# A change to a kernel

A Trainium2 kernel in raw Bass. Each change is traced through the code before it is run; then its result is given, and at the end why.

## The inputs

The reference program's inputs, by name, type and shape:

~~~text
x: float32 [6250, 256]
src: int32 [106250]
dst: int32 [106250]
L0_gnn_W_gcn: float32 [256, 64]
L0_gnn_b_gcn: float32 [64]
L0_gnn_W_out: float32 [64, 256]
L0_gnn_b_out: float32 [256]
L0_mix_w_qkv: float32 [256, 768]
L0_mix_b_qkv: float32 [768]
L0_mix_kln_g: float32 [32]
L0_mix_kln_b: float32 [32]
L0_mix_vln_g: float32 [32]
L0_mix_vln_b: float32 [32]
L0_mix_w1: float32 [256, 256]
L0_mix_b1: float32 [256]
L0_mix_w2: float32 [256, 256]
L0_mix_b2: float32 [256]
L0_ffn_Wr: float32 [256, 8]
L0_ffn_br: float32 [8]
L0_ffn_W1: float32 [8, 256, 256]
L0_ffn_b1: float32 [8, 256]
L0_ffn_g1: float32 [8, 256]
L0_ffn_be1: float32 [8, 256]
L0_ffn_m1: float32 [8, 256]
L0_ffn_v1: float32 [8, 256]
L0_ffn_W2: float32 [8, 256, 256]
L0_ffn_b2: float32 [8, 256]
L0_ffn_g2: float32 [8, 256]
L0_ffn_be2: float32 [8, 256]
L0_ffn_m2: float32 [8, 256]
L0_ffn_v2: float32 [8, 256]
L0_ffn_Wo: float32 [8, 256, 256]
L0_ffn_bo: float32 [8, 256]
L1_gnn_W: float32 [256, 256]
L1_gnn_att_src: float32 [8, 32]
L1_gnn_att_dst: float32 [8, 32]
L1_gnn_bias: float32 [256]
L1_mix_w_qkv: float32 [256, 1536]
L1_mix_w_out: float32 [512, 256]
L1_mix_b_out: float32 [256]
L1_ffn_W_gat: float32 [256, 16]
L1_ffn_att_src: float32 [4, 4]
L1_ffn_att_dst: float32 [4, 4]
L1_ffn_b_gat: float32 [16]
L1_ffn_ln_gamma: float32 [16]
L1_ffn_ln_beta: float32 [16]
L1_ffn_W1: float32 [4, 256, 512]
L1_ffn_b1: float32 [4, 512]
L1_ffn_W2: float32 [4, 512, 256]
L1_ffn_b2: float32 [4, 256]
L1_ffn_edge_index: int32 [2, 131072]
~~~

## The kernel

This version passes the check below. Parts that the changes do not touch are left out, as marked.

~~~python
import math
from contextlib import ExitStack
import concourse.bass as bass
from concourse import mybir
F32 = mybir.dt.float32
BF16 = mybir.dt.bfloat16
I32 = mybir.dt.int32
U32 = mybir.dt.uint32
ALU = mybir.AluOpType
ACT = mybir.ActivationFunctionType
AXX = mybir.AxisListType.X
ENG = mybir.EngineType
P = 128
N = 6250
D = 256
C = D // P
W = -(-N // P)
NP = W * P
TPI = 7
ITER = W // TPI
TOK = TPI * P
HALF = TOK // 2
assert W % TPI == 0 and HALF <= 512
HEADS = 8
# ... lines 25 to 31 left out
GROW = GH * GC + GH
E0, E1 = 8, 4
HID1 = 512
FH, FC = 4, 4
# ... lines 36 to 62 left out
    def sb(self, name, shape, dt=F32):
        return self.ctx.enter_context(self.nc.sbuf_tensor(f"{self.tag}_{name}", shape, dt, side=self.side))
    def ps(self, name, shape, dt=F32):
        return self.ctx.enter_context(self.nc.psum_tensor(f"{self.tag}_{name}", shape, dt))
    def sem(self, name):
        self.sems.append(self.nc.alloc_semaphore(f"{self.tag}_{name}"))
        return self.sems[-1]
class Steps:
    def __init__(self, eng, sem, start=0):
        self.eng, self.sem, self.n = eng, sem, start
# ... lines 73 to 104 left out
class Norm:
    def __init__(self, f, R, sets=1, small=False):
        self.R, self.sets = R, sets
        self.stats = f.sb("stats", [P, TPI, 6])
        self.mv = f.sb("mv", [P, TPI, 2])
        self.var = f.sb("var", [P, TPI])
        self.std = f.sb("std", [P, TPI])
        self.rstd = f.sb("rstd", [P, TPI])
        if not small:
            self.xn = f.sb("xn", [P, TPI, D])
            self.xt = f.sb("xt", [P, sets * TPI, C, P])
        self.pt = f.ps("pt", [P, 2, 512])
        self.s_stat, self.s_mv, self.s_var, self.s_std, self.s_rstd = (
            f.sem(n) for n in ("stat", "mv", "var", "std", "rstd"))
        self.s_seen = f.sem("seen")
        self.s_xn, self.s_tp, self.s_xt, self.s_xr = (f.sem(n) for n in ("xn", "tp", "xt", "xr"))
# ... lines 121 to 124 left out
    def tile_statistics(self, v, i, j):
        v.bn_stats(self.stats[:, j], xtile(self.R, TPI * i + j)).then_inc(self.s_stat, 1)
    def aggregate(self, v, i):
        v.wait_ge(self.s_stat, TPI * i + TPI)
        v.sem_inc(self.s_seen, 1)
        for j in range(TPI):
            v.bn_aggr(self.mv[:, j], self.stats[:, j]).then_inc(self.s_mv, 1)
        v.wait_ge(self.s_mv, TPI * i + TPI)
        v.tensor_scalar(self.var[:, :], self.mv[:, :, 1], LN_EPS, None, ALU.add).then_inc(self.s_var, 1)
    def normalise(self, v, i):
        R = self.R
        v.wait_ge(self.s_std, i + 1)
        v.reciprocal(self.rstd[:, :], self.std[:, :]).then_inc(self.s_rstd, 1)
        v.wait_ge(self.s_rstd, i + 1)
        v.wait_ge(self.s_tp, TPI * i)
        for j in range(TPI):
            v.tensor_scalar(self.xn[:, j], xtile(R, TPI * i + j), self.mv[:, j, 0:1], self.rstd[:, j:j + 1],
                            ALU.subtract, ALU.mult).then_inc(self.s_xn, 1)
# ... lines 143 to 147 left out
    def scalar_root(self, a, i):
        a.wait_ge(self.s_var, i + 1)
        a.activation(self.std[:, :], self.var[:, :], ACT.Sqrt).then_inc(self.s_std, 1)
    def place(self, i, j):
        return j if self.sets == 1 else TPI * (i % self.sets) + j
    def scalar_copy(self, a, i, j, keep=None):
        a.wait_ge(self.s_tp, TPI * i + j + 1)
        src = self.pt[:, j % 2, 0:C * P].rearrange("p (c t) -> p c t", c=C)
        if keep is None:
            a.activation(self.xt[:, self.place(i, j)], src, ACT.Copy).then_inc(self.s_xt, 1)
            a.sem_inc(self.s_xr, 1)
            return
        a.activation(self.xt[:, self.place(i, j)], src, ACT.Copy).then_inc(self.s_xt, 1)
        place = self.R.XT[:, :, :].rearrange("p c (w t) -> p c w t", t=P)[:, :, bass.ds(keep, 1), :]
        a.activation(place.rearrange("p c a t -> p c (a t)"), src, ACT.Copy).then_inc(self.s_xr, 1)
    def tensor(self, t, i, j):
        t.wait_ge(self.s_xn, TPI * i + j + 1)
# ... lines 165 to 167 left out
        mm.then_inc(self.s_tp, 1)
# ... lines 169 to 193 left out
class Prelude:
# ... lines 195 to 198 left out
    KV = 2 * HEADS * HC0
# ... lines 200 to 204 left out
    def store(cls, R, lo, n):
        return R.XT[:, :, :].rearrange("p c n -> p (c n)")[:, lo:lo + n]
# ... lines 207 to 209 left out
    def __init__(self, f, nc, R, A):
        self.nc, self.R, self.A = nc, R, A
        self.GROUPS = Stage1.first()
        self.wkv = self.weights(R)
        at = C * self.KV
# ... lines 215 to 230 left out
        self.std = f.sb("std", [P, 2, 2 * HEADS])
# ... lines 232 to 240 left out
        self.s_xt = [f.sem(f"xt{k}") for k in range(self.XTB)]
        self.s_c, self.s_kvp, self.s_kc, self.s_sq, self.s_red, self.s_var, self.s_std, self.s_k1, self.s_kv = (
            f.sem(n) for n in ("c", "kvp", "kc", "sq", "red", "var", "std", "k1", "kv"))
# ... lines 244 to 293 left out
        R = self.R
# ... lines 295 to 331 left out
    def scalar(self, a):
        R = self.R
        def taken(n):
# ... lines 335 to 341 left out
            a.activation(kc[:, self.HALFKV:self.KROW].rearrange("p (b e) -> p b e", e=self.VCOL)[:, :, 0:P],
                         src[:, self.HALFKV:self.KV].rearrange("p (b e) -> p b e", e=P), ACT.Copy).then_inc(self.s_kc, 1)
# ... lines 344 to 346 left out
        def root(n):
            a.wait_ge(self.s_var, n + 1)
            a.activation(self.std[:, n % 2], self.ssum[:, n % 2], ACT.Sqrt).then_inc(self.s_std, 1)
# ... lines 350 to 357 left out
    def vector(self, v):
        R = self.R
# ... lines 360 to 377 left out
        def variance(n):
            v.wait_ge(self.s_sq, n + 1)
            if n >= 2:
                v.wait_ge(self.s_std, n - 1)
# ... lines 382 to 385 left out
        def weigh(n):
            v.wait_ge(self.s_std, n + 1)
# ... lines 388 to 434 left out
class Front:
# ... lines 436 to 439 left out
    J = -(-GSLOTS // P)
    TILE_AT = HALVES - W
    COUNT_AT, KEYS_AT, RANKS_AT, PLACES_AT, SLOTS_AT, SPLIT_AT = 34, 36, 38, 40, 42, 50
    def __init__(self, f, nc, R, A):
        self.nc, self.R, self.A = nc, R, A
        J = self.J
        assert self.HALVES * self.BAT == GB and self.TILE_AT >= 1
        self.nm = Norm(f, R, self.SETS, small=True)
        self.wkv = Prelude.weights(R)
        at = C * Prelude.KV
        self.nm.xn = Prelude.store(R, at, TPI * D).rearrange("p (j d) -> p j d", j=TPI)
        at += TPI * D
        self.nm.xt = Prelude.store(R, at, self.SETS * TPI * C * P).rearrange("p (j c t) -> p j c t", j=self.SETS * TPI, c=C)
# ... lines 453 to 459 left out
        self.lo = f.sb("lo", [P, GB], BF16)
        self.hi = f.sb("hi", [P, GB], BF16)
# ... lines 462 to 469 left out
        self.std = f.sb("dstd", [P, W])
        self.wext = f.sb("wext", [P, C, GCN])
# ... lines 472 to 500 left out
        self.pext = f.ps("pext", [P, 2, 512])
# ... lines 502 to 509 left out
        self.s_w, self.s_kv, self.s_ep, self.s_ec, self.s_tab, self.s_xa = (
            f.sem(n) for n in ("w", "kv", "ep", "ec", "tab", "xa"))
        self.s_out = [f.sem(f"out{k}") for k in range(self.TABS)]
        self.s_xd = [f.sem(f"xd{j}") for j in range(self.SETS * TPI)]
# ... lines 514 to 526 left out
    def sync(self, s):
        A, R, nm = self.A, self.R, self.nm
        s.dma_start(self.di[:, :], A.gdst_t).then_inc(self.s_loaded, 16)
        s.dma_start(self.si[:, :], A.gsrc_t).then_inc(self.s_loaded, 16)
        for i in range(ITER):
            lo, hi = TPI * i, min(TPI * (i + 1), W - 1)
            s.dma_start(R.X[:, lo:hi, :], A.x[lo * P:hi * P, :].rearrange("(t p) d -> p t d", p=P)).then_inc(self.s_x[i], 16)
            if i == 1:
                s.dma_start(self.wext[:, :, :], rows(A.gcn_w)).then_inc(self.s_w, 16)
# ... lines 536 to 539 left out
        for n in range(W):
            i, j = divmod(n, TPI)
            s.wait_ge(nm.s_xt, n + 1)
            s.dma_start(R.xtd[n:n + 1, :, :].rearrange("a p d -> p (a d)"),
                        nm.xt[:, nm.place(i, j)].rearrange("p c t -> p (c t)")).then_inc(self.s_xd[nm.place(i, j)], 16)
# ... lines 545 to 551 left out
        for i in range(ITER):
            s.wait_ge(self.s_tab, i + 1)
            s.dma_start(R.tab0[i * TOK:(i + 1) * TOK, :].rearrange("(t p) d -> p t d", p=P), self.tabt[:, i % self.TABS])\
                .then_inc(self.s_out[i % self.TABS], 16)
        s.wait_ge(self.s_rout, 16)
        s.wait_ge(self.s_wout, 32)
        for k in range(self.TABS):
            s.wait_ge(self.s_out[k], 16 * ((ITER + self.TABS - 1 - k) // self.TABS))
        for k in range(self.SETS):
            for j in range(TPI):
                s.wait_ge(self.s_xd[nm.place(k, j)], 16 * ((ITER + self.SETS - 1 - k) // self.SETS))
    def pool(self, g):
        R, nm = self.R, self.nm
# ... lines 565 to 570 left out
    def tensor(self, t):
        R, nm = self.R, self.nm
# ... lines 573 to 578 left out
        def tile(n):
# ... lines 580 to 584 left out
            if n >= 2:
                t.wait_ge(self.s_ec, n - 1)
# ... lines 587 to 589 left out
            mm.then_inc(self.s_ep, 1)
# ... lines 591 to 618 left out
    def scalar(self, a):
        R, nm = self.R, self.nm
# ... lines 621 to 628 left out
        def taken(n):
            a.wait_ge(self.s_ep, n + 1)
            a.activation(self.xw[:, n, :], self.pext[:, n % 2, 0:GCN], ACT.Copy).then_inc(self.s_ec, 1)
        def normalise(i, j):
            if i >= ITER:
                return
            n = TPI * i + j
            a.wait_ge(nm.s_rstd, i + 1)
            if i:
                a.wait_ge(nm.s_tp, n - TPI + 1)
            a.activation(nm.xn[:, j], R.X[:, n, :], ACT.Identity, bias=R.less[:, n:n + 1],
                         scale=nm.rstd[:, j:j + 1]).then_inc(nm.s_xn, 1)
# ... lines 641 to 645 left out
        for n in range(W):
            i, j = divmod(n, TPI)
            if i >= self.SETS:
                a.wait_ge(self.s_ep, TPI * (i - self.SETS) + j + 1)
                a.wait_ge(self.s_xd[nm.place(i, j)], 16 * (i // self.SETS))
# ... lines 651 to 663 left out
        a.activation(self.std[:, :], self.std[:, :], ACT.Sqrt).then_inc(self.s_rooted, 1)
        def cast(i, k):
            if 0 <= i < ITER:
                x = self.xw[:, TPI * i:TPI * (i + 1), :]
                if k == 0:
                    a.wait_ge(self.s_scaled, i + 1)
                    if i >= self.TABS:
                        a.wait_ge(self.s_out[i % self.TABS], 16 * (i // self.TABS))
# ... lines 672 to 678 left out
    def vector(self, v):
        R, nm, J, last = self.R, self.nm, self.J, W - 1
# ... lines 681 to 695 left out
        def rates(i):
            v.wait_ge(nm.s_std, i + 1)
            v.wait_ge(nm.s_xn, TPI * i)
            st.then(v.reciprocal(nm.rstd[:, :], nm.std[:, :]))
            st.then(v.tensor_scalar(R.more[:, TPI * i:TPI * (i + 1)], nm.rstd[:, :], 1.0, None, ALU.add))
            v.scalar_tensor_tensor(R.less[:, TPI * i:TPI * (i + 1)], nm.mv[:, :, 0], -1.0, nm.rstd[:, :], ALU.mult, ALU.mult)\
                .then_inc(nm.s_rstd, 1)
# ... lines 703 to 794 left out
        def cut(i, k):
            if 0 <= i < ITER:
# ... lines 797 to 799 left out
                if k == 0:
                    v.tensor_tensor(x, x, part[0], ALU.subtract).then_inc(self.s_less, 1)
                else:
                    v.tensor_tensor(part[2], x, part[1], ALU.subtract).then_inc(self.s_tab, 1)
# ... lines 804 to 812 left out
        st.then(v.tensor_copy(self.lo[:, :], self.part[:, :]))
        st.then(v.tensor_scalar(self.part[:, :], self.si[:, :], 7, None, ALU.arith_shift_right))
        st.then(v.tensor_copy(self.hi[:, :], self.part[:, :]))
# ... lines 816 to 845 left out
        st.then(v.tensor_scalar(self.std[:, :], self.deg[:, 0:W], 1.0, None, ALU.max))
# ... lines 847 to 850 left out
        st.then(v.reciprocal(R.nsrc[:, :], self.std[:, :]))
        v.wait_ge(self.s_ec, W)
# ... lines 853 to 910 left out
def xtile(R, n):
    return R.X[:, bass.ds(n, 1), :].rearrange("p a d -> p (a d)")
class RouterSort:
    LOG, FREE = 17, 10
    SUB = [(k, b) for k in range(1, LOG + 1) for b in range(k - 1, -1, -1)]
    FIRST = FREE * (FREE + 1) // 2
    PIECE = 8
    UNIT1 = 1 + -(-FIRST // PIECE)
    COUNT0 = UNIT1 + 3 * (LOG - FREE)
    COUNTS = 8
    TOTAL = COUNT0 + (W - 1) // COUNTS
    KEEP = TOTAL + 2
    def __init__(self, f, nc, R, A):
        self.nc, self.R, self.A = nc, R, A
# ... lines 925 to 931 left out
        self.s_rec, self.s_part, self.s_step, self.s_piece, self.s_back, self.s_cnt, self.s_out = (
            f.sem(n) for n in ("srec", "spart", "sstep", "spiece", "sback", "scnt", "sout"))
    @classmethod
    def span(cls, u):
        if u < cls.UNIT1:
            lo = cls.PIECE * (u - 1)
            return max(lo, 0), max(min(lo + cls.PIECE, cls.FIRST), 0)
        k, part = divmod(u - cls.UNIT1, 3)
        lo = cls.FIRST + sum(cls.FREE + n for n in range(1, k + 1))
        if part == 0:
            return lo, lo + k + 1
        lo += k + 1 + (part - 1) * (cls.FREE // 2)
        return lo, lo + cls.FREE // 2
# ... lines 945 to 956 left out
    def sync_store(self, s):
        last = len(self.SUB)
        s.wait_ge(self.s_piece, self.COUNT0)
        s.dma_start(self.R.fkeys.rearrange("(p b) e -> p (b e)", p=P),
                    self.key[self.where(last, self.COUNT0)][:, :].bitcast(I32)).then_inc(self.s_out, 16)
        s.wait_ge(self.s_out, 16)
# ... lines 963 to 1015 left out
    def quarter(self, u, part, lo, hi):
        at, of = (max(part - 2, 0), 2) if self.turns(u) else (part, 4)
        if self.turns(u) and part < 2:
            return range(0)
        return range(lo + (hi - lo) * at // of, lo + (hi - lo) * (at + 1) // of)
    def vector(self, v, st, u, part):
# ... lines 1022 to 1031 left out
        elif self.COUNT0 <= u < self.TOTAL:
            lo = 1 + self.COUNTS * (u - self.COUNT0)
            for w in self.quarter(u, part, lo, lo + self.COUNTS):
# ... lines 1035 to 1045 left out
class Stage1:
# ... lines 1047 to 1061 left out
    def groups(cls, u):
        mark, at = cls.need(0), 0
        for n in range(1, ITER):
            end = E0 * (n - 1) + 6
            if u < end:
                lo = mark + (cls.need(n) - mark) * (u - at) // (end - at)
                return lo, mark + (cls.need(n) - mark) * (u + 1 - at) // (end - at)
# ... lines 1069 to 1071 left out
    def share(cls, u, k):
        lo, hi = cls.groups(u)
        return range(lo + (hi - lo) * k // 4, lo + (hi - lo) * (k + 1) // 4)
# ... lines 1075 to 1079 left out
    def uses(self):
# ... lines 1081 to 1083 left out
        out = coming(0, "mix", 4) + coming(0, "ht", 2) + coming(0, "y", PAIRS) + coming(0, "xt", PAIRS)
        out += coming(0, "lg", 1)
        for c in range(ITER):
            more = c + 1 < ITER
            for e in range(E0):
# ... lines 1089 to 1100 left out
                if e == 7 and more:
                    out += coming(c + 1, "xt", PAIRS) + coming(c + 1, "lg", 1)
        return out
    def __init__(self, f, nc, R, A):
        self.nc, self.R, self.A = nc, R, A
# ... lines 1106 to 1108 left out
        store = R.XT[:, :, :].rearrange("p c n -> p (c n)")
        size = E0 * C * D
        def weights(k):
            return store[:, k * size:(k + 1) * size].rearrange("p (e c d) -> p e c d", e=E0, c=C)
# ... lines 1113 to 1129 left out
        self.hid = f.sb("hid", [P, C, TOK])
# ... lines 1131 to 1134 left out
        self.mv = f.sb("mv", [P, TPI, 2])
        self.var = f.sb("var", [P, TPI])
        self.std = f.sb("std", [P, TPI])
        self.rstd = f.sb("rstd", [P, TPI])
        self.xn = f.sb("xn", [P, TPI, D])
        self.xt = f.sb("xt", [P, C, TOK])
# ... lines 1141 to 1144 left out
        self.h1 = f.sb("h1", [P, C, TOK])
        self.h2 = f.sb("h2", [P, C, TOK])
# ... lines 1147 to 1158 left out
        self.s_bs, self.s_mv, self.s_var, self.s_std, self.s_xn = (f.sem(n) for n in ("bs", "mv", "var", "std", "xn"))
# ... lines 1160 to 1163 left out
        self.at = {u: k for k, u in enumerate(self.uses())}
# ... lines 1165 to 1192 left out
        A, R = self.A, self.R
# ... lines 1194 to 1217 left out
    def tensor(self, t):
        R = self.R
# ... lines 1220 to 1263 left out
        def turn_rows(n, k):
            take("xt", n, k)
            t.wait_ge(self.s_xn, TPI * n + self.pair(k)[-1] + 1)
            for j in self.pair(k):
                for c in range(C):
                    o = (2 * (j - 2 * k) + c) * P
                    mm = t.transpose(self.side[:, o:o + P], self.xn[:, j, c * P:(c + 1) * P], R.ident[:, :])
            mm.then_inc(self.s_side, 1)
        def logits(n):
            take("lg", n, 0)
            t.wait_ge(self.s_sa, self.free[self.at["xt", n, self.PAIRS - 1]][1])
            for j in range(TPI):
                for c in range(C):
                    mm = t.matmul(self.side[:, j * E0:(j + 1) * E0], self.xt[:, c, j * P:(j + 1) * P], self.wr[:, c, :],
# ... lines 1278 to 1297 left out
        def layer(c, e, l, k):
# ... lines 1299 to 1307 left out
            if e == 0 and l == 0 and fb == 0:
                t.wait_ge(self.s_sa, self.free[self.at["xt", c, (1, self.PAIRS - 1)[h]]][1])
            src = self.h1 if l else self.xt
# ... lines 1311 to 1387 left out
    def scalar(self, a):
# ... lines 1389 to 1403 left out
        def spread_root(n):
            a.wait_ge(self.s_var, n + 1)
            a.activation(self.std[:, :], self.var[:, :], ACT.Sqrt).then_inc(self.s_std, 1)
        def rows_turned(n, k):
            arrived("xt", n, k)
            m = len(self.pair(k))
            a.activation(self.xt[:, :, 2 * k * P:(2 * k + m) * P].rearrange("p c (j t) -> p j c t", j=m),
# ... lines 1411 to 1481 left out
    def vector(self, v):
        R = self.R
# ... lines 1484 to 1524 left out
        def finish_sums(n):
            v.wait_ge(self.s_ndr, n + 1)
            h3 = self.hf[:, :, 0:GCN]
            st.then(v.reciprocal(self.nd[:, :], self.nd[:, :]))
# ... lines 1529 to 1542 left out
        def aggregate(n):
            v.wait_ge(self.s_bs, TPI * (n + 1))
            for j in range(TPI):
                v.bn_aggr(self.mv[:, j], self.stats[:, j]).then_inc(self.s_mv, 1)
            v.wait_ge(self.s_mv, TPI * (n + 1))
            v.tensor_scalar(self.var[:, :], self.mv[:, :, 1], LN_EPS, None, ALU.add).then_inc(self.s_var, 1)
        def deviation(n):
            v.wait_ge(self.s_std, n + 1)
            st.then(v.reciprocal(self.rstd[:, :], self.std[:, :]))
            if n:
                v.wait_ge(self.s_side, self.at["xt", n - 1, self.PAIRS - 1] + 1)
        def normalise(n, k):
            for j in self.pair(k):
                v.tensor_scalar(self.xn[:, j], x(n, j), self.mv[:, j, 0:1], self.rstd[:, j:j + 1], ALU.subtract,
                                ALU.mult).then_inc(self.s_xn, 1)
        wide = self.mx[:, :].unsqueeze(2).to_broadcast([P, TPI, E0])
        def take_logits(n):
# ... lines 1560 to 1564 left out
            st.then(v.tensor_tensor(self.lg[:, :, :], self.lg[:, :, :], wide, ALU.subtract))
            v.sem_inc(self.s_lg, 1)
        def weigh_gates(n):
            v.wait_ge(self.s_ex, n + 1)
            st.then(v.tensor_reduce(self.mx[:, :], self.lg[:, :, :], AXX, ALU.add))
            st.then(v.reciprocal(self.mx[:, :], self.mx[:, :]))
# ... lines 1571 to 1578 left out
            st.then(v.tensor_tensor(self.lg[:, :, :], self.gate[:, n % 2], self.gb[:, :, :], ALU.subtract))
            st.then(v.tensor_copy(self.gb[:, :, :], self.lg[:, :, :]))
            st.then(v.tensor_copy(g4[:, :, :, E0:2 * E0], every(self.gb[:, :, :])))
            st.then(v.tensor_tensor(self.lg[:, :, :], self.lg[:, :, :], self.gb[:, :, :], ALU.subtract))
# ... lines 1583 to 1611 left out
        st.then(v.reciprocal(scale[:, :, :], scale[:, :, :]))
        st.then(v.tensor_tensor(scale[:, :, :], scale[:, :, :], bn[:, :, 1, :], ALU.mult))
        st.then(v.tensor_tensor(shift[:, :, :], bn[:, :, 0, :], bn[:, :, 3, :], ALU.subtract))
# ... lines 1615 to 1620 left out
        for k in range(1, PARTS):
            st.then(v.tensor_tensor(self.bo[:, :], self.bo[:, :], self.bop[:, :], ALU.subtract))
# ... lines 1623 to 1631 left out
        for k in range(self.PAIRS):
            normalise(0, k)
        take_logits(0)
        for c in range(ITER):
            more = c + 1 < ITER
            for e in range(E0):
# ... lines 1638 to 1660 left out
                for k in range(self.PAIRS):
# ... lines 1662 to 1665 left out
                    if e == 7 and more:
                        normalise(c + 1, k)
# ... lines 1668 to 1675 left out
class RouterTables:
    J = -(-(-(-(FSLOTS + TURN) // P) * P) // P)
    def __init__(self, f, nc, R):
        self.nc, self.R = nc, R
        J = self.J
# ... lines 1681 to 1695 left out
        at = C * Stage2.KV + 2 * J * P
        self.cmp, self.mul = (Stage2.store(R, at + k * J * (W - 1), J * (W - 1)).rearrange("p (j w) -> p j w", j=J)
# ... lines 1698 to 1706 left out
        at = C * Stage2.KV
        self.srcf, self.dstf = (Stage2.store(R, at + k * J * P, J * P).rearrange("p (j e) -> p j e", e=P) for k in range(2))
# ... lines 1709 to 1714 left out
        (self.s_made, self.s_step, self.s_keyed, self.s_columns, self.s_moved, self.s_ordered, self.s_tabbed, self.s_cut,
         self.s_split, self.s_turned, self.s_put, self.s_out, self.s_short) = (f.sem(n) for n in (
# ... lines 1717 to 1726 left out
    def keys(self, v, st):
        R, row, last = self.R, self.row, W - 1
# ... lines 1729 to 1733 left out
        st.then(v.tensor_tensor(row[:, 1, 0:last], row[:, 0, 1:W], row[:, 0, 0:last], ALU.subtract))
# ... lines 1735 to 1747 left out
    def places(self, v, st):
        order, last, J = self.order, W - 1, self.J
# ... lines 1750 to 1754 left out
        st.then(v.tensor_tensor(order[:, 0, :], order[:, 0, :], self.ends[:, :], ALU.subtract))
        st.then(v.tensor_tensor(order[:, 0, :], order[:, 0, :], order[:, 1, :], ALU.add))
        st.then(v.tensor_tensor(self.gaps[:, 0, 1:W], order[:, 0, 1:W], order[:, 0, 0:last], ALU.subtract))
        st.then(v.tensor_tensor(self.gaps[:, 1, 1:W], order[:, 2, 1:W], order[:, 2, 0:last], ALU.subtract))
# ... lines 1759 to 1761 left out
        order, last, J = self.order, W - 1, self.J
# ... lines 1763 to 1775 left out
    def split(self, v, js):
        for j in js:
# ... lines 1778 to 1785 left out
            v.tensor_scalar(self.dstf[:, j], self.dsti[:, j % 2], self.off[:, j:j + 1], None, ALU.subtract)\
# ... lines 1787 to 1803 left out
            t.matmul(self.po[:, k * W:(k + 1) * W], self.col[0:W, k, :], self.move[0:W, :], start=True, stop=True)
        t.matmul(self.po[0:1, 3 * W:4 * W], self.rank[0:W, 0:1], self.R.ident[0:W, 0:W], start=True, stop=True)\
            .then_inc(self.s_ordered, 1)
    def turn(self, t, j):
        t.wait_ge(self.s_split, 2 * (j + 1))
        if j >= 2:
            t.wait_ge(self.s_put, 2 * (j - 1))
        t.transpose(self.pt[:, j % 2, 0:P], self.srcf[:, j], self.R.ident[:, :])
        t.transpose(self.pt[:, j % 2, P:2 * P], self.dstf[:, j], self.R.ident[:, :]).then_inc(self.s_turned, 1)
    def sync_slots(self, s):
        s.wait_ge(self.s_tabbed, 1)
        with self.nc.allow_non_contiguous_dma(reason="one number per slot, once"):
            s.dma_start(self.R.wdram[0:self.J * P].rearrange("(j p) -> p j", p=P), self.win_i[:, :]).then_inc(self.s_out, 16)
        s.dma_start(self.R.named, self.named[0:1, :, :].rearrange("a k w -> a (k w)")).then_inc(self.s_out, 16)
    def sync_edges(self, s):
        s.wait_ge(self.s_short, 1)
        s.dma_start(self.R.drowr.rearrange("(j p) e -> p j e", p=P), self.dstb[:, :, :]).then_inc(self.s_out, 16)
        s.wait_ge(self.s_put, 2 * self.J)
        s.dma_start(self.R.rsrcd, self.src_ix[:, :]).then_inc(self.s_out, 16)
        s.dma_start(self.R.rdreld, self.dst_rel[:, :]).then_inc(self.s_out, 16)
        s.wait_ge(self.s_out, 16 * 5)
def table1(nc, R, A):
# ... lines 1826 to 1832 stand in the diff
        gsum = f.sb("gsum", [P, C, 2 * HEADS])
        gmax = f.sb("gmax", [P, GH])
        pext = f.ps("pext", [P, 2, 512])
        s_w, s_kv, s_st, s_ready, s_ep, s_ec, s_out, s_gm = (
            f.sem(n) for n in ("w", "kv", "st", "ready", "ep", "ec", "out", "gm"))
# ... lines 1838 to 1843 stand in the diff
                s.dma_start(wext[:, :, 0:GH * GC], rows(A.gat_w)).then_inc(s_w, 16)
                for k, row in enumerate((A.gat_src, A.gat_dst)):
                    s.dma_start(att[:, k, :], spread(row)).then_inc(s_w, 16)
                s.dma_start(wkv, rows(A.m1_kv)).then_inc(s_kv, 16)
                for i in range(ITER):
                    for j in range(TPI):
# ... lines 1850 to 1863 stand in the diff
            def _(g):
                rt.pool(g)
                g.wait_ge(s_gm, 1)
                g.partition_all_reduce(R.gmaxa[:, :], gmax[:, :], P, bass.bass_isa.ReduceOp.max)
            @block.vector
            def _(v):
                st = Steps(v, s_st)
                nm.statistics(v, 0)
                nm.normalise(v, 0)
                v.wait_ge(s_w, 48)
                for c in range(C):
                    for k in range(2):
                        st.then(v.tensor_tensor(wa[:, :], wext[:, c, 0:GH * GC], att[:, k, :], ALU.mult))
                        o = GH * GC + k * GH
                        st.then(v.tensor_reduce(wext[:, c, o:o + GH], wa[:, :].rearrange("p (h c) -> p h c", h=GH),
                                                AXX, ALU.add))
# ... lines 1880 to 1889 stand in the diff
                        rt.places(v, qst)
                    if i == 2:
                        rt.slots(v, qst)
                    if i == 4:
                        rt.split(v, range(0, 5))
                    if i == 5:
                        rt.split(v, range(5, rt.J))
                    if i == 1:
                        v.wait_ge(s_kv, 16)
                    if 1 <= i < 1 + C:
                        w3 = wkv[:, i - 1, :].rearrange("p (g e) -> p g e", g=2 * HEADS)
                        st.then(v.tensor_reduce(gsum[:, i - 1, :], w3, AXX, ALU.add))
# ... lines 1902 to 1907 stand in the diff
                    .then_inc(s_gm, 1)
            @block.scalar
            def _(a):
                def taken(i, j):
                    n = TPI * i + j
                    a.wait_ge(s_ep, n + 1)
                    a.activation(R.gat[:, n, :], pext[:, n % 2, 0:GROW], ACT.Copy).then_inc(s_ec, 1)
                    a.activation(R.adl[:, n, 0:GH], pext[:, n % 2, GROW:EXT], ACT.Copy).then_inc(s_ec, 1)
# ... lines 1916 to 1924 stand in the diff
                        if j:
                            taken(i, j - 1)
                    taken(i, TPI - 1)
            @block.tensor
            def _(t):
                nm.tensor(t, 0, 0)
                for i in range(ITER):
                    for j in range(TPI):
                        n = TPI * i + j
                        if n + 1 < W:
                            t.wait_ge(nm.s_xt, n + 1 if j + 1 == TPI else n)
                            nm.tensor(t, *divmod(n + 1, TPI))
                        t.wait_ge(nm.s_xt, n + 1)
                        if n >= 2:
                            t.wait_ge(s_ec, 2 * (n - 1))
# ... lines 1940 to 1946 stand in the diff
                            rt.columns(t)
                        if (i, j) == (1, 3):
                            rt.ordered(t)
                        if (i, j) == (5, 5):
                            rt.turn(t, 0)
                            rt.turn(t, 1)
                        if i == 6:
                            rt.turn(t, j + 2)
                assert rt.J == TPI + 2
class Stage2:
    ROWS = 8
    HOTB = 4
    HOTT = 3
    BCB = 6
    HOTF = 4
    XTB = 2
    BANKS = 4
    GROUPS = GSLOTS // GROUP
    KV = 2 * HEADS * HC1
    HALFKV = KV // 2
    FEAT = GH * GC
    PAIRS = HALFKV // P
# ... lines 1969 to 1972 left out
    def store(cls, R, lo, n):
        return R.XT[:, :, :].rearrange("p c n -> p (c n)")[:, lo:lo + n]
    @classmethod
    def weights(cls, R):
        return cls.store(R, 0, C * cls.KV).rearrange("p (c n) -> p c n", c=C)
    def __init__(self, f, nc, R, A):
        self.nc, self.R, self.A = nc, R, A
        self.wkv = self.weights(R)
        at = C * self.KV
        self.rows = self.store(R, at, self.ROWS * GROUP * GROW).rearrange("p (b u d) -> p b u d", b=self.ROWS, u=GROUP)
        at += self.ROWS * GROUP * GROW
        self.kc = self.store(R, at, 2 * self.KV).rearrange("p (k n) -> p k n", k=2)
        at += 2 * self.KV
# ... lines 1986 to 1994 left out
        assert 2 * K * D <= C * self.KV and K * D + 2 * K * P <= 2 * self.KV
# ... lines 1996 to 2014 left out
        self.std = f.sb("std", [P, HEADS])
# ... lines 2016 to 2034 left out
        self.s_xt = [f.sem(f"xt{k}") for k in range(self.XTB)]
        self.s_kvp, self.s_kc, self.s_sq, self.s_var, self.s_std, self.s_k1, self.s_kv = (
            f.sem(n) for n in ("kvp", "kc", "sq", "var", "std", "k1", "kv"))
# ... lines 2038 to 2077 left out
    def pool(self, g):
        block_mask(g, Steps(g, self.s_mask), self.diag, HC1)
        for q in range(self.GROUPS):
# ... lines 2081 to 2083 left out
            for u in range(GROUP):
                t = GROUP * q + u
                g.indirect_dma_start(self.rows[:, b, u, :], None, self.R.tab1,
                                     bass.IndirectOffsetOnAxis(self.R.gsrc[:, t:t + 1], 0)).then_inc(self.s_rows[b], 16)
    def tensor(self, t):
        R = self.R
# ... lines 2090 to 2178 left out
    def scalar(self, a):
        R = self.R
# ... lines 2181 to 2221 left out
        def root(n):
            a.wait_ge(self.s_var, n + 1)
            a.activation(self.std[:, :], self.var[:, :], ACT.Sqrt).then_inc(self.s_std, 1)
# ... lines 2225 to 2229 left out
        a.activation(R.gat[:, :, self.FEAT:GROW], self.z0[:, :, :], ACT.Exp).then_inc(self.s_e0, 1)
# ... lines 2231 to 2242 left out
    def vector(self, v):
        R = self.R
# ... lines 2245 to 2279 left out
        def own_edges(q):
            lo, hi = GROUP * q, min(GROUP * q + GROUP, W)
            if lo >= hi:
                return
            _, ws = self.nc.values_load_multi_w_load_instructions(
                R.gperm[0:1, lo:hi], engines=(ENG.DVE,), min_val=0, max_val=W - 1,
                skip_runtime_bounds_check_because="a number of a window")
            for w in ws:
                a = R.gat[:, bass.ds(w, 1), 0:self.FEAT].rearrange("p a (h c) -> p (a h) c", h=GH)
                x = R.gat[:, bass.ds(w, 1), self.FEAT:GROW].rearrange("p a h -> p (a h)")
# ... lines 2290 to 2303 left out
        def weigh_values(n):
            v.wait_ge(self.s_std, n + 1)
            st.then(v.reciprocal(self.rs[:, :], self.std[:, :]))
# ... lines 2307 to 2309 left out
            u3 = self.kc[:, n % 2, self.HALFKV:self.KV].rearrange("p (h e) -> p h e", e=HC1)
# ... lines 2311 to 2346 left out
        st.then(v.tensor_tensor(z0, R.gat[:, :, self.FEAT:GROW], adst, ALU.add))
        st.then(v.tensor_tensor(adst, adst, lm, ALU.subtract))
        for k in range(PARTS):
            st.then(v.tensor_copy(self.adl[:, :, k, :], R.adl[:, :, :]))
            if k + 1 < PARTS:
                st.then(v.tensor_tensor(R.adl[:, :, :], R.adl[:, :, :], self.adl[:, :, k, :], ALU.subtract))
        v.sem_inc(self.s_lm, 1)
        st.then(v.scalar_tensor_tensor(z0, z0, 0.2, z0, ALU.mult, ALU.max))
        v.tensor_tensor(z0, z0, lm, ALU.subtract).then_inc(self.s_d0, 1)
# ... lines 2356 to 2361 left out
        for q in range(self.GROUPS):
            n, b = divmod(q, self.STEP)
            aws = placed(v, columns_of(R.gat, self.windows(ENG.DVE, q)))
# ... lines 2365 to 2377 left out
def router_table(nc, R, A):
    FX = FH * FC
    EXT = FX + 2 * FH
    with Phase(nc, "rtab") as f:
        nm = Norm(f, R, ITER, small=True)
        nm.xn = f.sb("xn", [P, TPI, D])
        nm.xt = R.gat[:, :, 0:D].rearrange("p w (c t) -> p w c t", c=C)
        s_xd = f.sem("xd")
        w = f.sb("w", [P, C, EXT])
        att = f.sb("att", [P, 2, FX])
        wa = f.sb("wa", [P, FX])
        den = R.gat[:, :, GH * GC:GROW]
# ... lines 2390 to 2397 left out
        with nc.Block() as block:
            @block.sync
            def _(s):
# ... lines 2401 to 2407 left out
                s.dma_start(R.rwin[0:1, :], R.wdram[0:RouterTables.J * P].unsqueeze(0)).then_inc(s_slots, 16)
# ... lines 2409 to 2412 left out
                for i in range(ITER):
# ... lines 2414 to 2416 left out
                    for j in range(TPI):
                        s.wait_ge(nm.s_xt, TPI * i + j + 1)
                        place = R.XT[:, :, :].rearrange("p c (w t) -> p c w t", t=P)[:, :, bass.ds(at[j], 1), :]
                        s.dma_start(place.rearrange("p c a t -> p c (a t)"), nm.xt[:, nm.place(i, j)])\
                            .then_inc(s_xd, 16)
                    s.wait_ge(s_e, 2 * i + 1)
                    s.dma_start(R.tabr[TOK * i:TOK * (i + 1), :].rearrange("(t p) d -> p t d", p=P),
# ... lines 2424 to 2427 left out
                s.wait_ge(s_xd, 16 * W)
            @block.vector
            def _(v):
                st = Steps(v, s_st)
                def scaled(i):
                    if i >= ITER:
                        return
                    a = R.gat[:, TPI * i:TPI * (i + 1), 0:GH * GC].rearrange("p t (h c) -> p t h c", c=GC)
# ... lines 2436 to 2440 left out
                def rates(i):
                    v.wait_ge(nm.s_std, i + 1)
                    v.wait_ge(nm.s_xn, TPI * i)
                    st.then(v.reciprocal(nm.rstd[:, :], nm.std[:, :]))
                    v.scalar_tensor_tensor(less[:, :], nm.mv[:, :, 0], -1.0, nm.rstd[:, :], ALU.mult, ALU.mult)\
                        .then_inc(nm.s_rstd, 1)
                st.then(v.tensor_scalar(den, den, 1e-30, None, ALU.max))
                st.then(v.reciprocal(den, den))
# ... lines 2449 to 2462 left out
                for i in range(ITER):
# ... lines 2464 to 2469 left out
                    p3 = pl[:, 0:TPI * EXT].rearrange("p (t e) -> p t e", e=EXT)
                    v.tensor_copy(R.racc[:, TPI * i:TPI * (i + 1), 0:FROW], p3[:, :, 0:FROW]).then_inc(s_e, 1)
                    v.tensor_copy(R.rdst[:, TPI * i:TPI * (i + 1), 0:FH], p3[:, :, FROW:EXT]).then_inc(s_e, 1)
                    if i == 0:
                        st.then(v.memset(R.racc[:, :, FROW:], 0.0))
                    if i == ITER - 3:
                        v.wait_ge(s_b, 16)
                        st.then(v.tensor_copy(b2p, bias[:, :, :]))
                        st.then(v.tensor_scalar(wa[0:PARTS, 0:1], R.ident[0:PARTS, 0:1], 1.0, None, ALU.subtract))
# ... lines 2479 to 2486 left out
            def _(g):
                for i in range(ITER):
                    g.wait_ge(s_m, i + 1)
                    x = R.X[:, TPI * i:TPI * (i + 1), :]
                    g.tensor_tensor(x, x, R.gat[:, TPI * i:TPI * (i + 1), 0:GH * GC], ALU.add).then_inc(s_p, 1)
# ... lines 2492 to 2494 left out
            def _(a):
                def normalise(i, j):
                    if i >= ITER:
                        return
                    n = TPI * i + j
                    a.wait_ge(nm.s_rstd, i + 1)
                    if i:
                        a.wait_ge(nm.s_tp, n - TPI + 1)
                    a.activation(nm.xn[:, j], R.X[:, n, :], ACT.Identity, bias=less[:, j:j + 1],
                                 scale=nm.rstd[:, j:j + 1]).then_inc(nm.s_xn, 1)
                nm.scalar_root(a, 0)
                for j in range(TPI):
                    normalise(0, j)
                nm.scalar_root(a, 1)
                for i in range(ITER):
                    for j in range(TPI):
                        nm.scalar_copy(a, i, j)
                        if j >= 2:
                            normalise(i + 1, j - 2)
                    for j in range(TPI - 2, TPI):
                        normalise(i + 1, j)
# ... lines 2516 to 2518 left out
            def _(t):
                nm.tensor(t, 0, 0)
                t.wait_ge(s_ready, 1)
                for i in range(ITER):
                    for j in range(TPI):
# ... lines 2524 to 2530 left out
                        for c in range(C):
                            mm = t.matmul(pl[:, j * EXT:(j + 1) * EXT], nm.xt[:, nm.place(i, j), c], w[:, c, :],
                                          start=(c == 0), stop=(c == C - 1))
                        mm.then_inc(s_l, 1)
class Stage3:
# ... lines 2536 to 2554 left out
    def __init__(self, f, nc, R, A, out):
        self.nc, self.R, self.A, self.out = nc, R, A, out
# ... lines 2557 to 2590 left out
        self.py = f.ps("py", [P, 2, 512])
# ... lines 2592 to 2600 left out
        self.s_h, self.s_g, self.s_y, self.s_take, self.s_x, self.s_out = (
            f.sem(n) for n in ("h", "g", "y", "take", "x", "out"))
        self.s_var, self.s_std, self.s_sc, self.s_soft = (f.sem(n) for n in ("var", "std", "sc", "soft"))
        self.plan()
    def plan(self):
# ... lines 2606 to 2625 left out
        self.batch, self.item, self.kept, self.place = {}, {}, [], {}
        self.freed, self.count_kept, self.final, moved = [], {}, [0] * len(self.units), 0
        self.final_at = [0] * len(self.units)
        for g in range(Q):
            for what, pair, k in self.steps[g]:
# ... lines 2631 to 2635 left out
                if g < self.ready[self.judge(u)] + 2:
                    used = [self.place[x] for x in self.kept if self.ready[self.judge(x[0])] + 1 + self.SHARES >= g]
                    slot = next(x for x in range(W) if x not in used)
                    self.kept.append((u, e, k))
                    self.place[u, e, k] = slot
# ... lines 2641 to 2690 left out
        R = self.R
# ... lines 2692 to 2752 left out
    def scalar(self, a):
        R = self.R
# ... lines 2755 to 2780 left out
        def root(u):
            n = self.judged[u][1]
            a.wait_ge(self.s_var, u + 1)
            a.activation(self.gr[:, 0:n], self.gr[:, 0:n], ACT.Sqrt).then_inc(self.s_std, 1)
# ... lines 2785 to 2816 left out
    def vector(self, v):
        R = self.R
        K, U, FX = self.K, self.UNIT, self.FEAT
# ... lines 2820 to 2848 left out
        def message(q):
# ... lines 2850 to 2860 left out
            st.then(v.tensor_tensor(rows, rows, part[:, :, 0, :], ALU.subtract))
            st.then(v.tensor_copy(part[:, :, 1, :], rows))
            v.tensor_tensor(part[:, :, 2, :], rows, part[:, :, 1, :], ALU.subtract).then_inc(self.s_part, 1)
# ... lines 2864 to 2872 left out
        def normal(u):
# ... lines 2874 to 2882 left out
            st.then(v.reciprocal(self.gz[:, 0:n], self.gz[:, 0:n]))
# ... lines 2884 to 2889 left out
            st.then(v.tensor_tensor(a, a, wide(m, n, FX), ALU.subtract))
# ... lines 2891 to 2893 left out
        def order(u):
# ... lines 2895 to 2897 left out
            v.wait_ge(self.s_std, u + 1)
            st.then(v.reciprocal(r, r))
# ... lines 2900 to 2913 left out
            v.tensor_tensor(s, s, wide(m, n, K), ALU.subtract).then_inc(self.s_sc, 1)
        def gates(u):
# ... lines 2916 to 2920 left out
            st.then(v.reciprocal(m, m))
            st.then(v.tensor_tensor(R.gate[:, r:r + n, :], s, wide(m, n, K), ALU.mult))
        def store(k):
            return R.XT[:, :, k * P:(k + 1) * P]
# ... lines 2925 to 2933 left out
        def take(pair, j, ws):
# ... lines 2935 to 2938 left out
            if (u, e, j) in self.place:
                if self.moved:
                    v.wait_ge(self.s_x, self.moved)
                v.tensor_copy(store(self.place[u, e, j]), y).then_inc(self.s_take, 1)
            else:
                update(u, e, j, y, ws[j])
        def stored(mine):
            for g in sorted({self.judge(x[0]) for x in mine}):
                r, n = self.judged[g]
                ws = self.ranked(ENG.DVE, r, n)
                part = [x for x in mine if self.judge(x[0]) == g]
                v.wait_ge(self.s_take, max(self.count_kept[x] for x in part))
                for u, e, j in part:
                    update(u, e, j, store(self.place[u, e, j]), ws[self.units[u][0] + j - r])
# ... lines 2953 to 2967 left out
        st.then(v.tensor_tensor(adst, adst, lm, ALU.subtract))
        for k in range(PARTS):
            st.then(v.tensor_copy(self.adr[:, :, k, :], R.rdst[:, :, :]))
            if k + 1 < PARTS:
                st.then(v.tensor_tensor(R.rdst[:, :, :], R.rdst[:, :, :], self.adr[:, :, k, :], ALU.subtract))
        v.sem_inc(self.s_lm, 1)
        st.then(v.scalar_tensor_tensor(z0, z0, 0.2, z0, ALU.mult, ALU.max))
        v.tensor_tensor(z0, z0, lm, ALU.subtract).then_inc(self.s_d0, 1)
# ... lines 2976 to 3018 left out
    def sync(self, s):
        A, R = self.A, self.R
# ... lines 3021 to 3034 left out
        def finished(u):
# ... lines 3036 to 3039 left out
            for j in range(full):
                s.dma_start(whole[:, bass.ds(ws[j], 1), :], R.X[:, bass.ds(ws[j], 1), :]).then_inc(self.s_out, 16)
            if full < n:
                s.dma_start(self.out[(W - 1) * P:N, :], R.X[0:N - (W - 1) * P, W - 1, :]).then_inc(self.s_out, 16)
# ... lines 3044 to 3051 left out
        s.wait_ge(self.s_out, 16 * W)
class Shared:
    pass
def build(nc, A, out):
    R = Shared()
    R.tab0 = nc.dram_tensor("tab0", [NP, GPAD], BF16).ap()
    R.tab1 = nc.dram_tensor("tab1", [NP, GROW], F32).ap()
    R.tabr = nc.dram_tensor("tabr", [NP, FROW], F32).ap()
    R.xtd = nc.dram_tensor("xtd", [W, P, C * P], F32).ap()
    R.fkeys = nc.dram_tensor("fkeys", [FB, P], I32).ap()
    R.drow = nc.dram_tensor("drow", [-(-(GSLOTS + TURN) // P) * P, P], BF16).ap()
    R.wdram = nc.dram_tensor("wdram", [16 * P], I32).ap()
    R.named = nc.dram_tensor("named", [1, 2 * W], I32).ap()
    R.rsrcd = nc.dram_tensor("rsrcd", [P, -(-(FSLOTS + TURN) // P) * P], U32).ap()
    R.rdreld = nc.dram_tensor("rdreld", [P, -(-(FSLOTS + TURN) // P) * P], BF16).ap()
    R.drowr = nc.dram_tensor("drowr", [-(-(FSLOTS + TURN) // P) * P, P], BF16).ap()
    GT, FT = -(-(GSLOTS + TURN) // P) * P, -(-(FSLOTS + TURN) // P) * P
    with Phase(nc, "all") as f, ExitStack() as late:
        R.ident = f.sb("ident", [P, P])
        R.identb = f.sb("identb", [P, P], BF16)
        R.iota = f.sb("iota", [P, P])
        R.ones = f.sb("ones", [P, P])
        R.mask = f.sb("mask", [P, W])
        R.X = f.sb("X", [P, W, D])
        R.XT = f.sb("XT", [P, C, NP])
        R.weff = f.sb("weff", [P, C, D])
        R.beff = f.sb("beff", [P, C])
        R.fstart = f.sb("fstart", [P, W])
        R.gmaxa = f.sb("gmaxa", [P, GH])
# ... lines 3081 to 3173 left out
~~~

## The check

Each version is built for the chip and then run in the instruction-level simulator with its race detector on. The run must end, and the outputs must be finite and agree with the reference within bounds. A version can fail by a data race, a semaphore race, a deadlock, NaN or inf, wrong values, a read of memory that it has not written, or a refusal by the build. The simulator fills memory that was never written with NaN and refuses most reads of bytes that still belong to an earlier tile.

## Change 1, to the kernel above

~~~diff
--- before.py
+++ after.py
@@ -1826,7 +1826,10 @@
     EXT = GROW + GH
     KV = 2 * HEADS * HC1
     with Phase(nc, "tab1") as f:
-        nm = Norm(f, R)
+        nm = Norm(f, R, sets=2, small=True)
+        nm.xn = f.sb("xn", [P, TPI, D])
+        at = C * Stage2.KV + 2 * RouterTables.J * (P + W - 1)
+        nm.xt = Stage2.store(R, at, 2 * TPI * D).rearrange("p (n c t) -> p n c t", c=C, t=P)
         wext = f.sb("wext", [P, C, EXT])
         att = f.sb("att", [P, 2, GH * GC])
         wa = f.sb("wa", [P, GH * GC])
@@ -1838,6 +1841,10 @@
         s_xd = [f.sem(f"xd{j}") for j in range(TPI)]
         wkv = Stage2.weights(R)
         rt = RouterTables(f, nc, R)
+        CUT = W - 3
+        def stored(s, lo, hi):
+            s.wait_ge(s_ec, 2 * hi)
+            s.dma_start(R.tab1[lo * P:hi * P, :].rearrange("(t p) d -> p t d", p=P), R.gat[:, lo:hi, :]).then_inc(s_out, 16)
         with nc.Block() as block:
             @block.sync
             def _(s):
@@ -1850,14 +1857,17 @@
                         n = TPI * i + j
                         s.wait_ge(nm.s_xt, n + 1)
                         s.dma_start(R.xtd[n:n + 1, :, :].rearrange("a p d -> p (a d)"),
-                                    nm.xt[:, j].rearrange("p c t -> p (c t)")).then_inc(s_xd[j], 16)
-                    s.wait_ge(s_ec, 2 * TPI * (i + 1))
-                    s.dma_start(R.tab1[i * TOK:(i + 1) * TOK, :].rearrange("(t p) d -> p t d", p=P),
-                                R.gat[:, TPI * i:TPI * (i + 1), :]).then_inc(s_out, 16)
+                                    nm.xt[:, nm.place(i, j)].rearrange("p c t -> p (c t)")).then_inc(s_xd[j], 16)
+                        if n == W - 2:
+                            stored(s, TPI * i, CUT)
+                    if i + 1 < ITER:
+                        stored(s, TPI * i, TPI * (i + 1))
+                    else:
+                        stored(s, CUT, W)
                     if i == 4:
                         rt.sync_slots(s)
                 rt.sync_edges(s)
-                s.wait_ge(s_out, 16 * ITER)
+                s.wait_ge(s_out, 16 * (ITER + 1))
                 for j in range(TPI):
                     s.wait_ge(s_xd[j], 16 * ITER)
             @block.gpsimd
@@ -1880,10 +1890,17 @@
                 v.sem_inc(s_ready, 1)
                 qst = Steps(v, rt.s_step)
                 rt.keys(v, qst)
+                def normalised(i):
+                    v.wait_ge(nm.s_std, i + 1)
+                    v.reciprocal(nm.rstd[:, :], nm.std[:, :]).then_inc(nm.s_rstd, 1)
+                    v.wait_ge(nm.s_rstd, i + 1)
+                    for j in range(TPI):
+                        v.wait_ge(nm.s_tp, TPI * (i - 1) + j + 1)
+                        v.tensor_scalar(nm.xn[:, j], xtile(R, TPI * i + j), nm.mv[:, j, 0:1], nm.rstd[:, j:j + 1],
+                                        ALU.subtract, ALU.mult).then_inc(nm.s_xn, 1)
                 for i in range(ITER):
                     if i + 1 < ITER:
                         nm.statistics(v, i + 1)
-                        nm.normalise(v, i + 1)
                     if i == 0:
                         rt.ranks(v, qst)
                     if i == 1:
@@ -1902,6 +1919,8 @@
                         st.then(v.tensor_scalar(gsum[:, i - 1, :], gsum[:, i - 1, :], 1.0 / HC1, None, ALU.mult))
                         st.then(v.tensor_tensor(w3, w3, gsum[:, i - 1, :].unsqueeze(2).to_broadcast([P, 2 * HEADS, HC1]),
                                                 ALU.subtract))
+                    if i + 1 < ITER:
+                        normalised(i + 1)
                 rt.put(v)
                 v.wait_ge(s_ec, 2 * W)
                 v.tensor_reduce(gmax[:, :], R.gat[:, :, GH * GC:GROW].rearrange("p t h -> p h t"), AXX, ALU.max)\
@@ -1916,9 +1935,9 @@
                 nm.scalar_root(a, 0)
                 for i in range(ITER):
                     for j in range(TPI):
-                        if i:
-                            a.wait_ge(s_ep, TPI * (i - 1) + j + 1)
-                            a.wait_ge(s_xd[j], 16 * i)
+                        if i >= 2:
+                            a.wait_ge(s_ep, TPI * (i - 2) + j + 1)
+                            a.wait_ge(s_xd[j], 16 * (i - 1))
                         nm.scalar_copy(a, i, j)
                         if j == TPI // 2 and i + 1 < ITER:
                             nm.scalar_root(a, i + 1)
@@ -1940,7 +1959,7 @@
                         if n == 0:
                             t.wait_ge(s_ready, 1)
                         for c in range(C):
-                            mm = t.matmul(pext[:, n % 2, 0:EXT], nm.xt[:, j, c], wext[:, c, :], start=(c == 0),
+                            mm = t.matmul(pext[:, n % 2, 0:EXT], nm.xt[:, nm.place(i, j), c], wext[:, c, :], start=(c == 0),
                                           stop=(c == C - 1))
                         mm.then_inc(s_ep, 1)
                         if (i, j) == (0, 3):
~~~

### Trace

1. Hunks in order.
 - `Norm(f, R, sets=2, small=True)`: `nm.xn` is a new SBUF tensor. `nm.xt` becomes a 14-place view of `R.XT` at offset `at`.
 - `CUT = W - 3` and `stored(s, lo, hi)`: touch `s_ec`, `R.tab1`, `R.gat`, `s_out`.
 - Sync loop: reads `nm.xt[:, nm.place(i, j)]`, still increments `s_xd[j]`, and splits the last store in two. The final wait becomes `16 * (ITER + 1)`.
 - Vector: `nm.normalise(v, i + 1)` is replaced by `normalised(i + 1)` at the end of the trip, with a per-tile wait on `s_tp`.
 - Scalar: the reuse waits move from one trip back to two.
 - Tensor: the matmul reads `nm.xt[:, nm.place(i, j), c]`.

2. Space in `R.XT`. `W` = 49, `TPI` = 7, `ITER` = 7, `NP` = 6272, so the store has 2 * 6272 = 12544 elements per partition. `rt.J` = 9 by `assert rt.J == TPI + 2`. `srcf` and `dstf` take 2*9*128 = 2304 elements from `C * Stage2.KV`; `cmp` and `mul` start at that point and take 2*9*48 = 864. The new `at` is `C * KV` + 3168, which is exactly where they end. The view takes 2*7*256 = 3584. `HC1` and some `RouterTables` views are left out, so the upper end and any further tenant cannot be checked. The printed tenants do not overlap.

3. Shape and naming. `"p (n c t) -> p n c t"` gives n = 14, with place(i, j) = 7*(i % 2) + j, 0 to 13. `scalar_copy` writes `self.xt[:, self.place(i, j)]`, the store and the matmul read the same place, and both wait for `s_xt` >= n + 1. Every place is written before its first read. `nm.xn` is assigned before the block, and `normalise` and `tensor` use `self.xn`, so `small=True` leaves no missing name.

4. Are the table stores counted properly? Trips 0 to 5 run `stored(s, TPI * i, TPI * (i + 1))`, six DMAs. At n = 47, i.e. (6,5), `stored(s, 42, 46)` waits for `s_ec` >= 92: tiles 0 to 45 done, two increments each. After n = 48, `stored(s, 46, 49)` waits for 98. That makes 8 DMAs, equal to `ITER + 1`. Could the wait at n = 47 block the engines? Tile 45 is (6,3); Scalar runs `taken(6, 3)` in trip j = 4, with no need of anything Sync does later for that trip. It closes.

5. Vector order. At i = 0, `rt.ranks` now precedes `normalised(1)`. The PE's router step at (0,3) needs only transposes up to n = 4, hence `xn` of trip 0, done before the loop. At i = 1, `rt.places` precedes `normalised(2)`; `rt.ordered(t)` at (1,3) needs transposes up to n = 11, hence `xn` of trip 1, written at the end of Vector's trip 0. The turns at (5,5) wait for `s_split` of pieces 0 and 1, made at i = 4 before `normalised(5)`. No cycle shows in the printed lines; the inner waits of the router helpers are partly left out.

6. `xn` reuse. `normalised(i)` waits for `s_tp` >= 7*(i-1)+j+1 before writing `xn[:, j]`: for i = 1, j = 0 it is 1, the transpose of (0,0). PE transposes finish in program order and the increment sits on the last of them, so the old reads are over. `rstd` is read after `v.wait_ge(nm.s_rstd, i + 1)`, and `s_xn` still climbs by one per tile, as `tensor` expects. `mv` is rewritten only by the next statistics, behind `v.wait_ge(self.s_stat, TPI * i + TPI)`, which counts `bn_stats` issued after its readers. `std` is rewritten after `s_var`, which Vector raises only after the reciprocal waited on through `s_rstd`.

7. `xt` reuse against the PE. For i >= 2, Scalar waits for `s_ep` >= 7*(i-2)+j+1, which counts matmul tile (i-2, j), the last reader of that place. At (2,0): 1. At (6,6): 35. It closes on the matmul's own `mm.then_inc(s_ep, 1)`.

8. `xt` reuse against the store DMA. The wait is `a.wait_ge(s_xd[j], 16 * (i - 1))`. At (2,0) it waits for `s_xd[0]` >= 16, meant to say the store of (0,0) from place 0 has ended. Which DMAs increment `s_xd[0]`? `s_xd` still has `TPI` members, `[f.sem(f"xd{j}") for j in range(TPI)]`, while there are 14 places. The store of (0,0) from place 0 and that of (1,0) from place 7 both add 16 to it. Can both be in flight when Scalar waits?

9. Tracing that: Sync issues store (1,0) once `s_xt` >= 8. Scalar's copy for (1,0) has i = 1, and `if i >= 2` skips any wait on `s_xd`. Between the two issues Sync runs `stored(s, 0, 7)`, which waits for `s_ec` >= 14, a Scalar count, not a DMA. So nothing printed holds store (1,0) until store (0,0) completes. Before the change, `a.wait_ge(s_xd[j], 16 * i)` stood before every copy from i = 1 on, so a second store on that semaphore could not be issued before the first was complete.

10. Does queue order help? The Trainium skill's DMA page says the completion increments come from up to 16 engines that finish independently, that completion is not FIFO per issuing engine, and that two DMAs in flight on one semaphore let a wait for the earlier pass on the later one's increments; it asks for one semaphore per in-flight slot. So 16 can be made of some +1s of (0,0) and some of (1,0). Scalar may then overwrite place 0 under the read. The middle trip (4, j) has the same form: it waits for 48 while stores (2, j) and (3, j) may both be in flight.

11. The other phase with two sets, `Front`, has `self.s_xd` over `range(self.SETS * TPI)` with waits of `16 * (i // self.SETS)`, one semaphore per place. The new code kept seven. The last wait, `s_xd[j]` >= 16 * 7, is the full total and is sound.

12. Weighing. Space, deadlock and order on the compute engines close as far as the lines show. The standing fault is the wait on `s_xd[j]`, met first at (2,0), which increments of two unordered DMAs can satisfy. A race detector should report it as a semaphore race. A plain data race on place 0 is the same fault's consequence and ranks behind it; values may well come out right in simulated timing. The forecast is a failure by semaphore race.

Verdict before the run: it fails with a semaphore race (chance of passing: 10 in 100).

### Result

The version failed with a semaphore race.

~~~text
SemaphoreRace: Activation (I-29741) waits for semaphore $118 tab1_xd0 >= 16, which can be met by SP (I-29047) (incremented it to 16) and also by SP (I-29063) (incremented it to 32): on hardware the wait may pass after either.
~~~

## Trying a fix

Steps 8 and 9 name this fault. Scalar's wait for `tab1_xd0` >= 16 at (2,0) can be met by store (0,0), reaching 16, or by (1,0), which raises it to 32. Each of the 14 places needs its own semaphore, with the waits recounted.

~~~diff
--- before.py
+++ after.py
@@ -1839,5 +1839,5 @@
         s_w, s_kv, s_st, s_ready, s_ep, s_ec, s_out, s_gm = (
             f.sem(n) for n in ("w", "kv", "st", "ready", "ep", "ec", "out", "gm"))
-        s_xd = [f.sem(f"xd{j}") for j in range(TPI)]
+        s_xd = [f.sem(f"xd{j}") for j in range(nm.sets * TPI)]
         wkv = Stage2.weights(R)
         rt = RouterTables(f, nc, R)
@@ -1858,5 +1858,5 @@
                         s.wait_ge(nm.s_xt, n + 1)
                         s.dma_start(R.xtd[n:n + 1, :, :].rearrange("a p d -> p (a d)"),
-                                    nm.xt[:, nm.place(i, j)].rearrange("p c t -> p (c t)")).then_inc(s_xd[j], 16)
+                                    nm.xt[:, nm.place(i, j)].rearrange("p c t -> p (c t)")).then_inc(s_xd[nm.place(i, j)], 16)
                         if n == W - 2:
                             stored(s, TPI * i, CUT)
@@ -1870,5 +1870,6 @@
                 s.wait_ge(s_out, 16 * (ITER + 1))
                 for j in range(TPI):
-                    s.wait_ge(s_xd[j], 16 * ITER)
+                    for k in range(nm.sets):
+                        s.wait_ge(s_xd[nm.place(k, j)], 16 * ((ITER + nm.sets - 1 - k) // nm.sets))
             @block.gpsimd
             def _(g):
@@ -1938,5 +1939,5 @@
                         if i >= 2:
                             a.wait_ge(s_ep, TPI * (i - 2) + j + 1)
-                            a.wait_ge(s_xd[j], 16 * (i - 1))
+                            a.wait_ge(s_xd[nm.place(i, j)], 16 * (i // 2))
                         nm.scalar_copy(a, i, j)
                         if j == TPI // 2 and i + 1 < ITER:
~~~

Before a place is written on trip i, its semaphore has had i // 2 stores, and the next store follows that write, so the count has one meaning. The last waits are 64 for the first seven places and 48 for the others, 49 stores in all. Seven more semaphores are needed; the 256 on the core, of which some are reserved, probably suffice. The larger risk is a fault hidden so far: a left-out view in `R.XT` past `cmp` and `mul`, or a left-out wait in a router helper. Chance of passing: 85 in 100.

The patched version passed the check.

The pass confirms that one semaphore per place, with the recounted waits, removes the race, and that the semaphores suffice and no hidden fault stops the check; the patched version was not run on a chip. The patch cures the fault without further order: both places of a column may still have stores in flight, so the two-trip distance is kept. No printed line shows another place to mend.

## Why change 1 failed

The deciding rule comes from the DMA page of the Trainium skill: engines finish independently, and two DMAs in flight on one semaphore can fill each other's count. Before the change, `a.wait_ge(s_xd[j], 16 * i)` stood before every copy from i = 1 on, so one store at most was open per semaphore.

On a chip Scalar could overwrite place 0 while the store still reads it, spoiling `R.xtd` (not run).

The trace in hindsight. The forecast was right. Steps 8 and 9 decided it and hold. Step 12 rightly put data damage on place 0 behind the semaphore race. Step 2 left the upper end of the `R.XT` view open and step 5 left the inner waits of the router helpers open; the patched version keeps those lines, so the simulator run settles both for the check only.

To carry over. When a buffer tracked by DMA completion semaphores is given more slots and its reuse wait moves back by a trip, check every store that can add to the semaphore besides those the wait counts: it must be ordered after the wait or after the completion of the counted stores. Where slots may be in flight together without such an order, give each its own semaphore and recount its waits.
